# A change to a kernel

A Trainium2 kernel in raw Bass. Each change is traced through the code before it is run; then its result is given, and at the end why.

## The inputs

From the reference program:

~~~python
kernel_name = 'mk_decoder_preln_d1_seqx_r2_4a93a6'
~~~

The reference program's inputs, by name, type and shape:

~~~text
x: float32 [2, 1024, 512]
ctx_1024: float32 [2, 2048, 512]
mask_BxSxS2_if1: int32 [2, 1024, 2048]
L0_attn_Wq: float32 [1024, 512]
L0_attn_Wk: float32 [1024, 512]
L0_attn_Wv: float32 [1024, 512]
L0_attn_Wo: float32 [512, 1024]
L0_attn_bo: float32 [512]
L0_attn_q_scale: float32 [16, 1, 64]
L0_attn_k_scale: float32 [16, 1, 64]
L0_xattn_w_q: float32 [512, 512]
L0_xattn_w_k: float32 [512, 512]
L0_xattn_w_v: float32 [512, 512]
L0_xattn_w_o: float32 [512, 512]
L0_ffn_Win: float32 [512, 64]
L0_ffn_bin_: float32 [64]
L0_ffn_W1: float32 [64, 16]
L0_ffn_b1: float32 [64, 16]
L0_ffn_W2: float32 [64, 16]
L0_ffn_b2: float32 [64]
L0_ffn_Wout: float32 [64, 512]
L0_ffn_bout: float32 [512]
~~~

## The kernel

This version passes the check below. Parts that the changes do not touch are left out, as marked.

~~~python
from contextlib import ExitStack
import concourse.bass as bass
from concourse import mybir
P = 128
B, N, D = 2, 1024, 512
L = 2048
H, DH = 16, 64
DK = 32
INNER = H * DH
T = B * N
M, HID = 64, 16
LN_EPS = 1e-5
# ... lines 13 to 48 left out
def decoder_layer(nc, x, ctxT, mask, wqkv, wo_xwqT, bo, qk_scale, xwkvT, xwoT,
                  win, bin_, w1, b1, w2, b2, wout, bout, out):
    top = ExitStack()
    with top:
# ... lines 53 to 66 left out
        ident = top.enter_context(nc.sbuf_tensor("ident", [P, P], F32))
# ... lines 68 to 83 left out
        def parts(stack, name, chunks):
            return [stack.enter_context(nc.sbuf_tensor(f"{name}_{k}", [P, chunks, D], F32R)) for k in ("hi", "lo")]
# ... lines 86 to 92 left out
        ffn_tiles = [top.enter_context(nc.sbuf_tensor(name, shape, F32)) for name, shape in (
# ... lines 94 to 110 left out
        output_projection(nc, sem, "e", attn2T_dram, sum2_dram, rsum2_dram, xwo, None,
                          x1_dram, None, ident, ffn=(ffn_tiles, s_ffn, out))
def self_attention(nc, sem, x, wqkv, qk_scale, attnT_dram, sum1_dram, ident, ones, ones_block, s_const,
                   scratch, flags, flag):
    with ExitStack() as outer:
# ... lines 116 to 138 left out
        with ExitStack() as ctx:
# ... lines 140 to 157 left out
            s_xn, s_tr, s_hi, s_lo = sem("ln_xn"), sem("ln_tr"), sem("ln_hi"), sem("ln_lo")
# ... lines 159 to 187 left out
            def _(dve):
                def low(n):
                    dve.wait_ge(s_hi, n + 1)
                    dve.tensor_tensor(xnT_lo[:, :, n * P:(n + 1) * P],
                                      tp[:, n % NB, :].rearrange("p (c t) -> p c t", c=DC),
                                      xnT_hi[:, :, n * P:(n + 1) * P].bitcast(F32), ALU.subtract).then_inc(s_lo, 1)
# ... lines 194 to 204 left out
                for i in range(4):
# ... lines 206 to 208 left out
                    for n in range(4 * i, 4 * i + 4):
                        if n >= NB:
                            dve.wait_ge(s_tr, n - NB + 1)
                        dve.tensor_scalar(xn[:, n % NB, :], xt[:, n, :], mv[:, n, 0:1], rstd[:, n:n + 1],
                                          ALU.subtract, ALU.mult).then_inc(s_xn, 1)
# ... lines 214 to 217 left out
                dve.tensor_tensor(prod[:], both_scales[:, :, 0], both_scales[:, :, 1], ALU.mult).then_inc(s_prod, 1)
                dve.wait_ge(s_prod, 1)
                dve.tensor_tensor(prod2[:], prod[:], prod[:], ALU.mult).then_inc(s_prod, 1)
# ... lines 221 to 228 left out
            def _(pe):
                pe.wait_ge(s_const, CONSTS)
                for n in range(tiles):
                    pe.wait_ge(s_xn, n + 1)
                    if n >= NB:
                        pe.wait_ge(s_lo, n - NB + 1)
# ... lines 235 to 238 left out
            def _(act):
                act.wait_ge(s_const, CONSTS)
                act.activation(ones_block[:], blocks[:], ACT.Copy)
                for n in range(tiles):
# ... lines 243 to 245 left out
                    act.activation(xnT_hi[:, :, n * P:(n + 1) * P],
                                   tp[:, n % NB, :].rearrange("p (c t) -> p c t", c=DC), ACT.Copy).then_inc(s_hi, 1)
        with ExitStack() as inner:
# ... lines 249 to 275 left out
            s_hi = sem("a_hi")
            s_lo = sem("a_lo")
# ... lines 278 to 289 left out
            def _(sp):
                def duplicate(v, par, k):
                    cols = slice(k * HALF, (k + 1) * HALF)
                    sp.wait_ge(s_hi, 8 * v + 4 * k + 4)
                    sp.wait_ge(s_lo, 8 * v + 4 * k + 4)
# ... lines 295 to 345 left out
            def _(pe):
                def project(v, par, p, b, t, first=False):
                    m = m_ps[t % 2]
                    if t in (0, 1):
# ... lines 350 to 352 left out
                        if not first:
                            pe.wait_ge(s_lo, 8 * v)
# ... lines 355 to 360 left out
                    else:
                        pe.wait_ge(s_lo, 8 * v + 4)
# ... lines 363 to 376 left out
                def scores(u, par, j, first=False):
                    if j == 0:
                        pe.wait_ge(s_hi, 8 * u + 8)
                        pe.wait_ge(s_lo, 8 * u + 8)
# ... lines 381 to 402 left out
                def sums(u, par):
                    pe.wait_ge(s_acc, 14 * (u + 1))
                    if isinstance(u, int) and u >= 2 * PAIRS - 2:
                        pe.wait_ge(s_lo, 8 * 2 * PAIRS)
# ... lines 407 to 455 left out
            def _(act):
# ... lines 457 to 463 left out
                def high(v, par, p, k):
                    cols = slice(k * HALF, (k + 1) * HALF)
                    for i, st in enumerate((q_st, kh_st)):
                        act.wait_ge(s_tr, 4 * v + 2 * k + i + 1)
                        for h in range(2):
                            rows = slice(64 * h, 64 * h + 64)
                            act.activation(st[par][h][rows, cols], m_ps[i][rows, :], ACT.Copy,
                                           scale=scales[rows, i:i + 1]).then_inc(s_hi, 1)
# ... lines 472 to 488 left out
                def body(p, first, last):
                    for b in range(2):
# ... lines 491 to 494 left out
                        for j in range(1, TT):
                            exps(u, b, j, f0)
                            if nxt:
# ... lines 498 to 507 left out
                                if j == 6 and b == 0 and not last:
                                    act.wait_ge(s_proj, 8 * (u + 2))
                                    act.wait_ge(s_lo, 8 * (u + 2))
# ... lines 511 to 532 left out
            def _(dve):
# ... lines 534 to 539 left out
                def normalise(v, par, k):
# ... lines 541 to 545 left out
                    for t in range(2):
                        qk = qkv[par][:, 2 * k + t, 0:2 * P].rearrange("p (h d) -> p h d", d=DH)
                        last = dve.tensor_tensor(qk, qk,
                                                 rn[:, k % 2, 4 * t:4 * t + 4].unsqueeze(2).to_broadcast([P, 4, DH]),
                                                 ALU.mult)
                    last.then_inc(s_unit, 1)
                def low(v, par, p, k):
                    cols = slice(k * HALF, (k + 1) * HALF)
                    for i, (st, dst) in enumerate(((q_st, q_st), (kh_st, kl_st))):
                        for h in range(2):
                            rows = slice(64 * h, 64 * h + 64)
                            to = slice(64 - 64 * h, 128 - 64 * h) if i == 0 else rows
                            dve.wait_ge(s_hi, 8 * v + 4 * k + 2 * i + h + 1)
                            dve.scalar_tensor_tensor(out=dst[par][h][to, cols], in0=m_ps[i][rows, :],
                                                     scalar=scales[rows, i:i + 1],
                                                     in1=st[par][h][rows, cols].bitcast(F32),
                                                     op0=ALU.mult, op1=ALU.subtract).then_inc(s_lo, 1)
# ... lines 563 to 627 left out
def exact_inputs(nc, sem, xnT_hi, xnT_lo, wqkv, qk_scale, gq_dram, gk_dram, gv_dram, ident, flag):
    with ExitStack() as ctx:
# ... lines 630 to 695 left out
        def _(dve):
            taken = dve.value_load(flag, min_val=0, max_val=1)
            with dve.If(taken > 0):
                with dve.Fori(0, PAIRS) as p:
                    dve.wait_ge(s_whi, p + 1)
                    dve.tensor_tensor(w_lo[:], w_raw[:], w_hi[:].bitcast(F32), ALU.subtract).then_inc(s_wlo, 1)
                    with dve.Fori(0, B * TT) as t:
# ... lines 703 to 712 left out
                        dve.tensor_tensor(qk, qk, rn[:].unsqueeze(2).to_broadcast([P, 4, DH]), ALU.mult)\
# ... lines 714 to 732 left out
def exact_attention(nc, sem, tag, flag, G, HG, K, W, KT, scale, load_q, load_k, load_v, mask, store_o, store_sums, ones):
    with ExitStack() as ctx:
# ... lines 735 to 755 left out
        def s(name):
            return sem(tag + name)
# ... lines 758 to 768 left out
        def over_units(eng, work):
            for b in range(B):
                with eng.Fori(0, G) as g:
# ... lines 772 to 826 left out
        def _(dve):
            taken = dve.value_load(flag, min_val=0, max_val=1)
            with dve.If(taken > 0):
                def masked(step):
                    dve.wait_ge(s_sc, step + 1)
                    dve.tensor_scalar(logits[:], sc_ps[:], scale, None, ALU.mult).then_inc(s_v, 1)
# ... lines 833 to 837 left out
                    dve.tensor_scalar(penalty[:], keep[:], 1.0, 1e9, ALU.subtract, ALU.mult).then_inc(s_v, 1)
                    dve.tensor_tensor(kept[:], logits[:], keep[:], ALU.mult).then_inc(s_v, 1)
# ... lines 840 to 880 left out
def cross_flag(nc, ctx, sem, flag_data):
# ... lines 882 to 890 left out
    def vector(dve):
# ... lines 892 to 895 left out
        dve.tensor_tensor(prod[:], top_q[:], top_k[:], ALU.mult).then_inc(s_red, 1)
# ... lines 897 to 909 left out
def context_projections(nc, sem, ctxT, mask, xwkvT, k2_dram, v2_dram, ones_block, norm2_k, mask_min,
                        sum_dram, rsum_dram, ahead_dram, ahead):
    CH = L // HALF
    with ExitStack() as ctx:
# ... lines 914 to 925 left out
        CHUNKS = B * CH
        MP = mask_min.shape[1]
        mask_rows = mask.rearrange("b l t -> (b l t)").rearrange("(n i p v) -> i n p v", n=CHUNKS, i=MP, p=P)
        mask_sb = [sb(f"c_mask{i}", [P, B * L * N // (MP * CHUNKS * P)], mybir.dt.int32) for i in range(2)]
# ... lines 930 to 938 left out
        s_hi, s_lo = sem("c_hi"), sem("c_lo")
# ... lines 940 to 950 left out
        def _(sp):
# ... lines 952 to 965 left out
            with sp.Fori(0, CH) as jc:
                for b in range(B):
                    n = B * jc + b
                    sp.wait_ge(s_hi, n + 1)
                    sp.wait_ge(s_lo, n + 1)
# ... lines 971 to 978 left out
                    for g in range(GROUPS):
                        for i, part in enumerate((k_hi, k_lo)):
                            sp.dma_start(k2_dram[GROUPS * b + g, :, i, :, bass.ds(jc * HALF, HALF)],
                                         words(part[:, g, :])).then_inc(s_kst, 16)
# ... lines 983 to 992 left out
            for i in range(2):
                sp.wait_ge(s_mask[i], 16 * (MP // 2 * CHUNKS + 1))
            sp.wait_ge(s_rst, 16)
        @block.scalar
        def _(act):
# ... lines 998 to 1000 left out
            for i in range(2):
                act.wait_ge(s_w[i], 16)
                act.activation(w_hi[:, i], w_raw[:, i], ACT.Copy).then_inc(s_whi, 1)
                if i == 0:
                    act.wait_ge(s_raw[0], 16)
                    act.activation(c_hi[0][:], c_raw[0][:], ACT.Copy).then_inc(s_hi, 1)
            with act.Fori(0, CH) as jc:
                for b in range(B):
# ... lines 1009 to 1011 left out
                    act.activation(c_hi[1 - b][:], c_raw[1 - b][:], ACT.Copy).then_inc(s_hi, 1)
# ... lines 1013 to 1028 left out
        def _(dve):
# ... lines 1030 to 1034 left out
            for i in range(2):
                dve.wait_ge(s_whi, i + 1)
                dve.tensor_tensor(w_lo[:, i], w_raw[:, i], w_hi[:, i].bitcast(F32), ALU.subtract).then_inc(s_wlo, 1)
                if i == 0:
                    dve.wait_ge(s_hi, 1)
                    dve.tensor_tensor(c_lo[0][:], c_raw[0][:], c_hi[0][:].bitcast(F32), ALU.subtract).then_inc(s_lo, 1)
            dve.wait_ge(s_den, 16)
            dve.reciprocal(rden[:], den[:]).then_inc(s_rden, 1)
            with dve.Fori(0, CH) as jc:
                for b in range(B):
                    n = B * jc + b
                    dve.wait_ge(s_hi, n + 2)
                    dve.tensor_tensor(c_lo[1 - b][:], c_raw[1 - b][:], c_hi[1 - b][:].bitcast(F32),
                                      ALU.subtract).then_inc(s_lo, 1)
# ... lines 1049 to 1065 left out
        def _(pe):
# ... lines 1067 to 1069 left out
            with pe.Fori(0, CH) as jc:
                for b in range(B):
                    n = B * jc + b
                    pe.wait_ge(s_hi, n + 1)
                    pe.wait_ge(s_lo, n + 1)
# ... lines 1075 to 1267 left out
                                          ALU.add).then_inc(s_acc, 1)
                    else:
                        dve.wait_ge(s_acc, added(it, f, on_dve[on_dve.index(j) - 1], pair))
                        dve.tensor_tensor(acc[f][:, cols], acc[f][:, cols], probs[s % NP][:, cols],
                                          ALU.add).then_inc(s_acc, 1)
            def collect(it, f):
                dve.wait_ge(s_pv, STEPS * it + JT * (f + 1) + NP)
                dve.wait_ge(s_ost[f], 16 * (it + 1))
                dve.tensor_copy(o_sb[f][:], o_ps[:]).then_inc(s_osb, 1)
            def collect_sums(it, f):
                dve.wait_ge(s_den, NH * it + f + 1)
                dve.wait_ge(s_dst[f], 16 * (it + 1))
                dve.tensor_copy(den_sb[f][:], den_ps[:]).then_inc(s_dsb, 1)
            with dve.Fori(0, ITS) as it:
                for j in on_dve:
                    add(it, 0, j)
                collect(it, 0)
                add(it, 1, on_dve[0])
                collect_sums(it, 0)
                for j in on_dve[1:]:
                    add(it, 1, j)
                collect(it, 1)
                collect_sums(it, 1)
            dve.wait_ge(s_flag, 1)
def output_projection(nc, sem, tag, attn_dram, sum_dram, rsum_dram, w, bias, res_dram, keep_dram, ident, query=None, ffn=None):
    C, HP = rsum_dram.shape[1], rsum_dram.shape[2]
    W = P // HP
    CH = N // HALF
    CHUNKS = B * CH
    TC = HALF // P
    NY = 1 if ffn is None else 3
    with ExitStack() as ctx:
        def sb(name, shape, dt=F32):
            return ctx.enter_context(nc.sbuf_tensor(tag + name, shape, dt))
        w_hi, w_lo = w
        o_raw = sb("oraw", [P, C, HALF])
        r_bc = sb("rbc", [P, C, HALF])
        NO = 1 if ffn is None else 2
        o_hi = [sb(f"ohi{i}", [P, C, HALF], F32R) for i in range(NO)]
        o_lo = [sb(f"olo{i}", [P, C, HALF], F32R) for i in range(NO)]
        res = sb("res", [P, TC, D])
        y = sb("y", [P, NY, TC, D])
        xn = sb("xn", [P, TC, D])
        stats = sb("stats", [P, TC, 6])
        mv = sb("mv", [P, TC, 2])
        var = sb("var", [P, TC])
        rstd = sb("rstd", [P, TC])
        mhalf = sb("mhalf", [P, TC])
        xT_hi = sb("xThi", [P, DC, HALF], F32R)
        xT_lo = sb("xTlo", [P, DC, HALF], F32R)
        o_ps = [ctx.enter_context(nc.psum_tensor(f"{tag}o_ps{i}", [P, HALF], F32)) for i in range(TC)]
        t_ps = [ctx.enter_context(nc.psum_tensor(f"{tag}t_ps{i}", [P, HALF], F32)) for i in range(2)]
        z_ps = [ctx.enter_context(nc.psum_tensor(f"{tag}z_ps{i}", [P, HALF], F32)) for i in range(2)]
        if sum_dram is not None:
            den = sb("den", [P, SUMS])
            rden = sb("rden", [P, SUMS])
        if bias is not None:
            bias_bc = sb("bias", [P, D])
        if query is not None:
            (wq_hi, wq_lo), q2_dram, ones_block, norm2_q, ahead_dram, ahead = query
            ahead_raw = sb("ahead", [P, DC, D])
            q_hi = sb("qhi", [P, GROUPS, HALF], F32R)
            q_lo = sb("qlo", [P, GROUPS, HALF], F32R)
            q_sq = sb("qsq", [P, 2, HALF], F32R)
        else:
            (wi_raw, small, bin_sb, b2_sb, wo2, bout_bc), s_small, out = ffn
            HH = HID // 2
            NR = 4
            wi_hi = sb("wihi", [P, DC, P], F32R)
            wi_lo = sb("wilo", [P, DC, P], F32R)
            s_sb = sb("ssb", [P, HALF])
            relu = sb("relu", [P, NR, HALF])
            g_sb = sb("gsb", [P, 2, HALF])
            fin = sb("fin", [P, 2, D])
        turned = t_ps + z_ps
        def s(name):
            return sem(tag + "_" + name)
        s_den, s_rden, s_rst = s("den"), s("rden"), s("rst")
        s_bias, s_mhalf = s("bias"), s("mhalf")
        s_o = [s(f"o{i}") for i in range(2)]
        s_rb = [s(f"rb{i}") for i in range(2)]
        s_res = s("res")
        s_resb = s("resb")
        s_div, s_hi, s_lo = s("div"), s("hi"), s("lo")
        s_mm = s("mm")
        s_y, s_yst = s("y"), s("yst")
        s_st, s_ag, s_var, s_rstd = s("st"), s("ag"), s("var"), s("rstd")
        s_xn, s_tr, s_thi, s_tlo = s("xn"), s("tr"), s("thi"), s("tlo")
        s_z = s("z")
        if query is not None:
            s_qhi, s_qlo, s_qst = s("qhi"), s("qlo"), s("qst")
            s_ahead, s_ahi = s("ahead"), s("ahi")
            s_qsq, s_norm, s_top = s("qsq"), s("norm"), s("top")
        else:
            s_wi = s("wi")
            s_s, s_relu, s_g = s("s"), s("relu"), s("g")
            s_f, s_yb, s_fin, s_fst = s("f"), s("yb"), s("fin"), [s("fst0"), s("fst1")]
        block = ctx.enter_context(nc.Block())
        def part(k):
            return slice(k * HALF // 2, (k + 1) * HALF // 2)
        def tokens(dram, n):
            return dram[n // CH].rearrange("(c t q) d -> c q t d", q=P, t=TC)[n % CH]
        @block.sync
        def _(sp):
            def load_sums(n, k):
                for h in range(HP):
                    sp.dma_start(r_bc[h * W:(h + 1) * W, :, part(k)],
                                 rsum_dram[n // CH].rearrange("c h t -> h c t")[h]
                                 .rearrange("c (n t) -> c n t", n=2 * CH)[:, n % CH * 2 + k, :]
                                 .unsqueeze(0).to_broadcast([W, C, HALF // 2])).then_inc(s_rb[k], 16)
            def load_outputs(n, k):
                sp.dma_start(o_raw[:, :, part(k)], attn_dram[n // CH].rearrange("c q t -> q c t")
                             .rearrange("q c (n t) -> q c n t", n=2 * CH)[:, :, n % CH * 2 + k, :]).then_inc(s_o[k], 16)
            def store_queries(n):
                for g in range(GROUPS):
                    sp.wait_ge(s_qlo, GROUPS * n + g + 1)
                    for i, part in enumerate((q_hi, q_lo)):
                        sp.dma_start(q2_dram.rearrange("(b g) h s q t -> b g h s q t", g=GROUPS)
                                     [n // CH, g, :, i, :, n % CH * HALF:(n % CH + 1) * HALF],
                                     words(part[:, g, :])).then_inc(s_qst, 16)
            def store_result(n):
                for t in range(TC):
                    sp.wait_ge(s_fin, TC * n + t + 1)
                    sp.dma_start(tokens(out, n)[:, t, :], fin[:, t % 2, :]).then_inc(s_fst[t % 2], 16)
            if sum_dram is not None:
                sp.dma_start(den[:], by_partition(sum_dram)).then_inc(s_den, 16)
            load_outputs(0, 0)
            if sum_dram is not None:
                sp.wait_ge(s_rden, 1)
                sp.dma_start(by_partition(rsum_dram), rden[:]).then_inc(s_rst, 16)
                load_outputs(0, 1)
                sp.wait_ge(s_rst, 16)
                load_sums(0, 0)
                load_sums(0, 1)
                sp.dma_start(res[:], tokens(res_dram, 0)).then_inc(s_res, 16)
            else:
                load_sums(0, 0)
                load_outputs(0, 1)
                load_sums(0, 1)
                sp.dma_start(res[:], tokens(res_dram, 0)).then_inc(s_res, 16)
            if bias is not None:
                sp.dma_start(bias_bc[:], bias.partition_broadcast(P)).then_inc(s_bias, 16)
            if query is not None:
                sp.dma_start(ahead_raw[:], ahead_dram.rearrange("(c q) e -> q c e", q=P)).then_inc(s_ahead, 16)
            for n in range(CHUNKS + 2):
                if n + 1 < CHUNKS:
                    for k in range(2):
                        sp.wait_ge(s_div, 2 * n + k + 1)
                        load_sums(n + 1, k)
                        sp.wait_ge(s_lo, 2 * n + k + 1)
                        load_outputs(n + 1, k)
                if ffn is not None and n >= 2:
                    store_result(n - 2)
                if n < CHUNKS:
                    sp.wait_ge(s_y, TC * (n + 1))
                    if n + 1 < CHUNKS:
                        sp.dma_start(res[:], tokens(res_dram, n + 1)).then_inc(s_res, 16)
                    if keep_dram is not None:
                        sp.dma_start(tokens(keep_dram, n), y[:, 0]).then_inc(s_yst, 16)
                if query is not None and 1 <= n <= CHUNKS:
                    store_queries(n - 1)
            if keep_dram is not None:
                sp.wait_ge(s_yst, 16 * CHUNKS)
            if query is not None:
                sp.wait_ge(s_qst, 16 * 2 * GROUPS * CHUNKS)
# ... lines 1433 to 1438 stand in the diff
            pool.wait_ge(s_mhalf, 1)
            for n in range(CHUNKS):
                if bias is not None:
                    pool.wait_ge(s_bias, 16)
                    pool.wait_ge(s_res, 16 * (n + 1))
# ... lines 1444 to 1449 stand in the diff
                    pool.wait_ge(s_small, FFN_LOADS)
                    pool.wait_ge(s_rstd, n + 1)
                    pool.wait_ge(s_xn, TC * (n + 1))
                    pool.tensor_tensor(y[:, n % NY], y[:, n % NY], bout_bc[:].unsqueeze(1).to_broadcast([P, TC, D]),
                                       ALU.add).then_inc(s_yb, 1)
# ... lines 1455 to 1465 stand in the diff
                                  ALU.subtract)\
                    .then_inc(s_lo, 1)
            def residual(n, t):
                if t == 0:
                    if bias is not None:
                        dve.wait_ge(s_resb, n + 1)
                    else:
                        dve.wait_ge(s_res, 16 * (n + 1))
                    if keep_dram is not None and n >= 1:
                        dve.wait_ge(s_yst, 16 * n)
                    if n >= 1:
                        dve.wait_ge(s_xn, TC * n)
                    if ffn is not None and n >= NY:
                        dve.wait_ge(s_fin, TC * (n - NY + 1))
                dve.wait_ge(s_mm, TC * n + t + 1)
                dve.tensor_tensor(y[:, n % NY, t, :], o_ps[t][:], res[:, t, :], ALU.add).then_inc(s_y, 1)
                dve.wait_ge(s_y, TC * n + t + 1)
                dve.bn_stats(stats[:, t, :], y[:, n % NY, t, :]).then_inc(s_st, 1)
                dve.wait_ge(s_st, TC * n + t + 1)
                dve.bn_aggr(mv[:, t, :], stats[:, t, :]).then_inc(s_ag, 1)
            def variance(n):
                dve.wait_ge(s_ag, TC * (n + 1))
                dve.tensor_scalar(var[:], mv[:, :, 1], LN_EPS, None, ALU.add).then_inc(s_var, 1)
            def normalise(n):
                dve.wait_ge(s_rstd, n + 1)
                if n >= 1:
                    dve.wait_ge(s_tr, TC * n)
                for t in range(TC):
                    dve.tensor_scalar(xn[:, t, :], y[:, n % NY, t, :], mv[:, t, 0:1], rstd[:, t:t + 1],
                                      ALU.subtract, ALU.mult).then_inc(s_xn, 1)
            def low_transposed(n):
                for t in range(TC):
                    dve.wait_ge(s_thi, TC * n + t + 1)
                    cols = slice(t * P, (t + 1) * P)
                    dve.tensor_tensor(xT_lo[:, :, cols], turned[t][:].rearrange("p (c t) -> p c t", c=DC),
                                      xT_hi[:, :, cols].bitcast(F32), ALU.subtract).then_inc(s_tlo, 1)
            def low_queries(n, g):
                if g == 0 and n >= 1:
                    dve.wait_ge(s_qst, 16 * 2 * GROUPS * n)
                dve.wait_ge(s_qhi, GROUPS * n + g + 1)
                dve.tensor_tensor(q_lo[:, g, :], z_ps[g % 2][:], q_hi[:, g, :].bitcast(F32),
                                  ALU.subtract).then_inc(s_qlo, 1)
            def top_norm(n, g):
                dve.wait_ge(s_norm, GROUPS * n + g + 1)
                dve.tensor_reduce(norm2_q[:, n // CH, n % CH, g:g + 1], t_ps[g % 2][:], AX_X, ALU.max).then_inc(s_top, 1)
            def units_in(n):
                dve.wait_ge(s_small, FFN_LOADS)
                dve.wait_ge(s_z, n + 1)
                if n >= 1:
                    dve.wait_ge(s_relu, HH * n)
                dve.tensor_scalar(s_sb[:], z_ps[0][:], bin_sb[:, 0:1], None, ALU.add).then_inc(s_s, 1)
            def units_out(n):
                if n >= 2:
                    dve.wait_ge(s_f, TC * (n - 1))
                g = g_sb[:, n % 2, :]
                for j in range(HH):
                    dve.wait_ge(s_relu, HH * n + j + 1)
                    if j == 0:
                        dve.tensor_scalar(g, relu[:, 0, :], small[:, 2 * HH:2 * HH + 1], b2_sb[:, 0:1],
                                          ALU.mult, ALU.add).then_inc(s_g, 1)
                    else:
                        dve.wait_ge(s_g, HH * n + j)
                        dve.scalar_tensor_tensor(out=g, in0=relu[:, j % NR, :],
                                                 scalar=small[:, 2 * HH + j:2 * HH + j + 1], in1=g,
                                                 op0=ALU.mult, op1=ALU.add).then_inc(s_g, 1)
            def result(n, t):
                dve.wait_ge(s_yb, n + 1)
                dve.wait_ge(s_f, TC * n + t + 1)
                stores = n * TC // 2 + t // 2
                if stores:
                    dve.wait_ge(s_fst[t % 2], 16 * stores)
                dve.tensor_tensor(fin[:, t % 2, :], z_ps[(t + 1) % 2][:], y[:, n % NY, t, :], ALU.add)\
                    .then_inc(s_fin, 1)
            if sum_dram is not None:
# ... lines 1540 to 1546 stand in the diff
                dve.tensor_tensor(ahead[1][:], ahead_raw[:], words(ahead[0][:]), ALU.subtract)
            if ffn is not None:
                dve.wait_ge(s_wi, 1)
                dve.tensor_tensor(wi_lo[:], wi_raw[:], wi_hi[:].bitcast(F32), ALU.subtract).then_inc(s_wi, 1)
# ... lines 1551 to 1558 stand in the diff
                        if ffn is not None and t == 2 and n + 1 < CHUNKS:
                            low(n + 1, 0)
                            low(n + 1, 1)
                        if ffn is not None and n >= 2 and t >= 2:
                            result(n - 2, 2 * t - 4)
                            result(n - 2, 2 * t - 3)
                        if t == 0 and ffn is None and n >= 2:
                            top_norm(n - 2, 2)
                            top_norm(n - 2, 3)
                    variance(n)
                elif ffn is None:
                    for g in range(2, GROUPS):
                        top_norm(n - 2, g)
                elif n > CHUNKS:
                    for t in range(TC):
                        result(n - 2, t)
                if n == CHUNKS:
                    low_transposed(n - 1)
                if 1 <= n <= CHUNKS:
                    if ffn is None:
                        low_queries(n - 1, 0)
                    else:
                        units_in(n - 1)
                        if n == CHUNKS:
                            for t in range(TC):
                                result(n - 2, t)
                if ffn is None and n + 1 < CHUNKS:
                    low(n + 1, 0)
                    low(n + 1, 1)
                if 1 <= n <= CHUNKS:
                    if ffn is None:
                        for g in range(1, GROUPS):
                            low_queries(n - 1, g)
                    else:
                        if n < CHUNKS:
                            normalise(n)
                        units_out(n - 1)
                if n < CHUNKS and (ffn is None or n == 0):
                    normalise(n)
                if ffn is None and 1 <= n <= CHUNKS:
                    for g in range(2):
                        top_norm(n - 1, g)
        @block.scalar
        def _(act):
            def high(n):
                for k in range(2):
                    act.wait_ge(s_div, 2 * n + k + 1)
                    if n >= NO:
                        act.wait_ge(s_mm, TC * (n - NO + 1))
                    act.activation(o_hi[n % NO][:, :, part(k)], o_raw[:, :, part(k)], ACT.Copy).then_inc(s_hi, 1)
            def high_transposed(n):
                for t in range(TC):
                    act.wait_ge(s_tr, TC * n + t + 1)
                    act.activation(xT_hi[:, :, t * P:(t + 1) * P],
                                   turned[t][:].rearrange("p (c t) -> p c t", c=DC), ACT.Copy).then_inc(s_thi, 1)
            def high_queries(n):
                if n >= 1:
                    act.wait_ge(s_qst, 16 * 2 * GROUPS * n)
                for g in range(GROUPS):
                    act.wait_ge(s_z, GROUPS * n + g + 1)
                    act.activation(q_hi[:, g, :], z_ps[g % 2][:], ACT.Copy).then_inc(s_qhi, 1)
                    act.wait_ge(s_qhi, GROUPS * n + g + 1)
                    if GROUPS * n + g >= 2:
                        act.wait_ge(s_norm, GROUPS * n + g - 1)
                    act.activation(q_sq[:, g % 2, :], words(q_hi[:, g, :]), ACT.Square).then_inc(s_qsq, 1)
            def relus(n):
                act.wait_ge(s_s, n + 1)
                for j in range(HH):
                    if HH * n + j >= NR:
                        act.wait_ge(s_g, HH * n + j - NR + 1)
                    act.activation(relu[:, j % NR, :], s_sb[:], ACT.Relu, bias=small[:, HH + j:HH + j + 1],
                                   scale=small[:, j:j + 1]).then_inc(s_relu, 1)
            high(0)
            if query is not None:
                act.wait_ge(s_ahead, 16)
                act.activation(ahead[0][:], ahead_raw[:], ACT.Copy).then_inc(s_ahi, 1)
            if ffn is not None:
                act.wait_ge(s_small, FFN_LOADS)
                act.activation(wi_hi[:], wi_raw[:], ACT.Copy).then_inc(s_wi, 1)
            for n in range(CHUNKS + 1):
                if ffn is not None and n + 1 < CHUNKS:
                    high(n + 1)
                if n >= 1:
                    high_transposed(n - 1)
                if ffn is None and n + 1 < CHUNKS:
                    high(n + 1)
                if n >= 1:
                    if ffn is None:
                        high_queries(n - 1)
                    else:
                        relus(n - 1)
        @block.tensor
        def _(pe):
            def project(n, then):
                for t in range(TC):
                    if t % 2 == 0:
                        pe.wait_ge(s_hi, 2 * n + t // 2 + 1)
                        pe.wait_ge(s_lo, 2 * n + t // 2 + 1)
                    if n >= 1:
                        pe.wait_ge(s_y, TC * (n - 1) + t + 1)
                    tok = slice(t * P, (t + 1) * P)
                    for c in range(C):
                        pe.matmul(o_ps[t][:], o_hi[n % NO][:, c, tok], w_hi[:, c, :], start=(c == 0), stop=False)
                        pe.matmul(o_ps[t][:], o_hi[n % NO][:, c, tok], w_lo[:, c, :], start=False, stop=False)
                        last = pe.matmul(o_ps[t][:], o_lo[n % NO][:, c, tok], w_hi[:, c, :], start=False, stop=(c == C - 1))
                    last.then_inc(s_mm, 1)
                    if t == 0 and query is not None and n >= 2:
                        norm(n - 2, 2)
                        norm(n - 2, 3)
                    then(t)
            def transpose(n):
                if query is not None and n >= 1:
                    pe.wait_ge(s_top, GROUPS * n)
                for t in range(TC):
                    pe.wait_ge(s_xn, TC * n + t + 1)
                    if t < 2 and n >= 1:
                        pe.wait_ge(s_tlo, TC * n)
                    if t == 2 and n >= 1:
                        if query is not None:
                            pe.wait_ge(s_qlo, GROUPS * n)
                        else:
                            pe.wait_ge(s_s, n)
                            if n >= 2:
                                pe.wait_ge(s_fin, TC * (n - 1))
                    for c in range(DC):
                        last = pe.transpose(turned[t][:, c * P:(c + 1) * P], xn[:, t, c * P:(c + 1) * P], ident[:])
                    last.then_inc(s_tr, 1)
            def three(ps, a_hi, a_lo):
                for c in range(DC):
                    pe.matmul(ps, a_hi(c), xT_hi[:, c, :], start=(c == 0), stop=False)
# ... lines 1689 to 1705 left out
            def units(n):
# ... lines 1707 to 1709 left out
                done = n if n < CHUNKS - 1 else n - 1
# ... lines 1711 to 1713 left out
            def last_product(n, t):
                if t == 0:
                    pe.wait_ge(s_g, HH * (n + 1))
                    pe.wait_ge(s_tlo, TC * min(n + 2, CHUNKS))
                    pe.wait_ge(s_s, n + 1 if n + 2 < CHUNKS else CHUNKS)
# ... lines 1719 to 1722 left out
            for n in range(CHUNKS + 2):
                def then(t):
                    if t == 1 and 1 <= n <= CHUNKS:
                        transpose(n - 1)
                        if ffn is not None and n == CHUNKS:
                            units(n - 1)
                    if ffn is not None and n >= 2 and t >= 2:
                        last_product(n - 2, 2 * t - 4)
                        last_product(n - 2, 2 * t - 3)
                if n < CHUNKS:
# ... lines 1733 to 1739 left out
                if 1 <= n <= CHUNKS:
                    if ffn is None:
                        queries(n - 1)
                    elif n < CHUNKS:
# ... lines 1744 to 1774 left out
~~~

## The check

Each version is built for the chip and then run in the instruction-level simulator with its race detector on. The run must end, and the outputs must be finite and agree with the reference within bounds. A version can fail by a data race, a semaphore race, a deadlock, NaN or inf, wrong values, a read of memory that it has not written, or a refusal by the build. The simulator fills memory that was never written with NaN and refuses most reads of bytes that still belong to an earlier tile.

## Change 1, to the kernel above

~~~diff
--- before.py
+++ after.py
@@ -1433,6 +1433,11 @@
             else:
                 for i in range(2):
                     sp.wait_ge(s_fst[i], 8 * TC * CHUNKS)
+        def divide(eng, n, k):
+            eng.wait_ge(s_o[k], 16 * (n + 1))
+            eng.wait_ge(s_rb[k], 16 * HP * (n + 1))
+            eng.tensor_tensor(o_raw[:, :, part(k)], o_raw[:, :, part(k)], r_bc[:, :, part(k)], ALU.mult)\
+                .then_inc(s_div, 1)
         @block.gpsimd
         def _(pool):
             pool.memset(mhalf[:], -0.5).then_inc(s_mhalf, 1)
@@ -1444,6 +1449,10 @@
                     pool.tensor_tensor(res[:], res[:], bias_bc[:].unsqueeze(1).to_broadcast([P, TC, D]), ALU.add)\
                         .then_inc(s_resb, 1)
                     pool.wait_ge(s_resb, n + 1)
+                if n + 1 < CHUNKS:
+                    for k in range(2):
+                        divide(pool, n + 1, k)
+                        pool.wait_ge(s_div, 2 * (n + 1) + k + 1)
                 pool.wait_ge(s_var, n + 1)
                 pool.tensor_tensor(rstd[:], var[:], mhalf[:], ALU.pow).then_inc(s_rstd, 1)
                 if ffn is not None:
@@ -1455,11 +1464,6 @@
                     pool.wait_ge(s_yb, n + 1)
         @block.vector
         def _(dve):
-            def divide(n, k):
-                dve.wait_ge(s_o[k], 16 * (n + 1))
-                dve.wait_ge(s_rb[k], 16 * HP * (n + 1))
-                dve.tensor_tensor(o_raw[:, :, part(k)], o_raw[:, :, part(k)], r_bc[:, :, part(k)], ALU.mult)\
-                    .then_inc(s_div, 1)
             def low(n, k):
                 dve.wait_ge(s_hi, 2 * n + k + 1)
                 dve.tensor_tensor(o_lo[n % NO][:, :, part(k)], o_raw[:, :, part(k)], words(o_hi[n % NO][:, :, part(k)]),
@@ -1540,7 +1544,7 @@
                 dve.wait_ge(s_den, 16)
                 dve.reciprocal(rden[:], den[:]).then_inc(s_rden, 1)
             for k in range(2):
-                divide(0, k)
+                divide(dve, 0, k)
                 low(0, k)
             if query is not None:
                 dve.wait_ge(s_ahi, 1)
@@ -1551,8 +1555,6 @@
             for n in range(CHUNKS + 2):
                 if n < CHUNKS:
                     for t in range(TC):
-                        if n + 1 < CHUNKS and t - (2 if ffn is None else 0) in (0, 1):
-                            divide(n + 1, t % 2)
                         residual(n, t)
                         if t == 1 and n >= 1:
                             low_transposed(n - 1)
~~~

### Trace

1. The diff, in order.
 - Hunk 1: `divide(eng, n, k)` becomes a shared helper. It touches `o_raw`, `r_bc` and semaphores `s_o[k]`, `s_rb[k]`, `s_div`.
 - Hunk 2: GpSimd gains `divide(pool, n + 1, k)` for k = 0, 1 in each trip with `n + 1 < CHUNKS`. Each is followed by `pool.wait_ge(s_div, 2 * (n + 1) + k + 1)`, and both stand before the `s_var` wait.
 - Hunk 3: the VectorE-local `divide` is removed.
 - Hunk 4: the prologue calls `divide(dve, 0, k)`, so chunk 0 stays on VectorE.
 - Hunk 5: the VectorE calls for chunks 1 and up, inside the `t` loop, are removed.
 No buffer, bank or shape changes.

2. Operand legality. `o_raw` and `r_bc` come from `sb(...)`, so both are fp32 in SBUF, `[P, C, HALF]`. The new GpSimd instruction multiplies equal slices `[:, :, part(k)]` in place. The Trainium skill's GPSIMD page bars that engine from PSUM, and no PSUM operand appears. An elementwise multiply there is slower, but legal. This closes.

3. Does the later placement close a cycle? With `N` = 1024 and four chunks (`HALF` = 512, as `TC` = 4 and the `t` indices suggest), GpSimd trip 0 needs `s_o[k] >= 32` and `s_rb[k] >= 32*HP`.
 - SP trip 0 issues those loads after `s_div >= k+1` and `s_lo >= k+1`. Both come from the VectorE prologue. GpSimd then raises `s_div` to 3 and 4, and only afterwards waits for `s_var >= 1`.
 - Without ffn, VectorE trip 0 does the residuals, `variance(0)`, `low(1, 0)`, `low(1, 1)`, `normalise(0)`. `low(1, ·)` needs `s_hi` 3 and 4. ScalarE gives those after `s_div` 3 and 4 and `s_mm >= 4`. GpSimd has done the divisions by then, so nothing in this chain waits on `rstd`.
 - With ffn, `low(1, ·)` stands at t == 2 of trip 0, before `variance(0)`. GpSimd divides chunk 1 before its wait on `s_var`, so this also moves.

4. Middle trip, n = 1. `divide(pool, 2, k)` needs SP trip 1, which waits for `s_div` 3, 4 and `s_lo` 3, 4. These come from GpSimd trip 0 and VectorE trip 0. Before that, SP trip 0 waits for `s_y >= 4`, from the residuals of trip 0. With ffn, GpSimd also waits at the end of trip 0 for `s_xn >= 4`, raised by `normalise(0)` in VectorE trip 0. That does not require chunk 2. At n = 2 SP has already passed `store_queries(0)` in its trip 1. That needs `s_qlo` 1..4 from VectorE trip 1, whose `low(2, ·)` needs GpSimd trip 1, already served. At n = 3 no division is issued. No cycle appears in the printed lines.

5. Data ordering of a moved division in steady state. GpSimd writes `o_raw` part k for chunk n+1 after the DMA count on `s_o[k]`. The DMA was issued after `s_lo >= 2n+k+1`, and `low(n, k)` itself waits for `s_hi`, so both readers of the old data are finished. The write reaches ScalarE through `s_div`, and VectorE's `low` through `s_hi`. `r_bc` is refilled only after `s_div`. All this holds provided that each `s_div` value identifies one particular division.

6. Does it? Formerly every `s_div` increment came from VectorE, a strict FIFO engine, so value v meant the v-th division. Now increments 1 and 2 are VectorE's and 3 onward are meant to be GpSimd's. The question is whether GpSimd's first increment is ordered after VectorE's second.
 - VectorE prologue: `divide(dve, 0, 0)`, `low(0, 0)`, `divide(dve, 0, 1)`, `low(0, 1)`.
 - SP trip 0, k = 0: `sp.wait_ge(s_div, 1)`, `load_sums(1, 0)`, `sp.wait_ge(s_lo, 1)`, `load_outputs(1, 0)`. Neither wait involves part 1 of chunk 0.
 - GpSimd: `divide(pool, 1, 0)` waits for `s_o[0] >= 32` and `s_rb[0] >= 32*HP`. Both semaphores belong to part 0, and their second loads were issued in the k = 0 lines above.
 The chain reaching GpSimd therefore contains `divide(dve, 0, 0)` and `low(0, 0)`, but not `divide(dve, 0, 1)`.

7. Could another GpSimd wait order it? Before the division, trip 0 has `s_mhalf >= 1` and, with a bias, `s_bias`, `s_res >= 16` and `s_resb >= 1`. The first `res` load is issued after the part 1 loads without waiting for their completion, and it waits on no VectorE division. So `s_res` does not imply `divide(dve, 0, 1)`. The `s_var` wait stands after the divisions. In the final ffn call there is no bias, so even those waits are absent. Nothing orders the two increments.

8. The schedule this permits: `s_div` = 1 after `divide(dve, 0, 0)`. VectorE finishes `low(0, 0)` and then waits on `s_o[1] >= 16` or `s_rb[1] >= 16*HP`, or is still executing its second division. SP has loaded part 0 of chunk 1. GpSimd executes `divide(pool, 1, 0)`, and `s_div` becomes 2. Two waits can be met by that increment:
 - `act.wait_ge(s_div, 2)` in `high(0)`, k = 1, which then rounds an undivided `o_raw[:, :, part(1)]`;
 - `sp.wait_ge(s_div, 2)` in SP trip 0, k = 1, which then issues `load_sums(1, 1)` over `r_bc` part 1, still read by `divide(dve, 0, 1)`.
 On a usual timing the DMA takes longer than the VectorE operation and the numbers may come out right. That is timing, not a semaphore order.

9. Does the new `pool.wait_ge(s_div, 3)` close it? It comes after the GpSimd increment. Reaching 3 needs both VectorE increments plus GpSimd's own, so it orders `divide(pool, 1, 1)` and everything later. It does nothing for the first GpSimd increment. The exposure is exactly VectorE's increment 2 against GpSimd's first, in each call to `output_projection`.

10. Weighing. Engine legality, deadlock and steady-state data reuse close. The remaining fault is the handover of `s_div` between engines: a wait for 2 can be met by either VectorE's `divide(dve, 0, 1)` or GpSimd's `divide(pool, 1, 0)`. The possible data races on `o_raw` and `r_bc` follow only from that ambiguity, so the semaphore race ranks first. The forecast is that the race detector reports a semaphore race on `s_div`.

Verdict before the run: it fails with a semaphore race (chance of passing: 12 in 100).

### Result

The version failed with a semaphore race.

~~~text
SemaphoreRace: Pool (I-7476) increments semaphore 138:b_div from 2 to 3 and is not ordered after SP (I-7381)'s wait for it >= 2, which can be met by DVE (I-7527) (incremented it to 2) and also by this update: on hardware the wait may pass after either.
~~~

## Trying a fix

Steps 6 to 9 found this: Pool I-7476 is `divide(pool, 1, 0)`, DVE I-7527 is `divide(dve, 0, 1)`, and SP I-7381 waits for `b_div` >= 2. The repair must order Pool's first increment after DVE's second; a Pool wait for 2 before the divisions supplies it.

~~~diff
--- before.py
+++ after.py
@@ -1451,4 +1451,5 @@
                     pool.wait_ge(s_resb, n + 1)
                 if n + 1 < CHUNKS:
+                    pool.wait_ge(s_div, 2 * (n + 1))
                     for k in range(2):
                         divide(pool, n + 1, k)
~~~

In trip 0 the new wait for 2 can be met only by both VectorE increments, so every GpSimd increment follows those that the SP and ScalarE waits count. Later trips already hold their count. The new risk is a deadlock, but the VectorE prologue needs only its loads and ScalarE's `high(0)`, neither of which needs GpSimd. A second race on `o_raw` or `r_bc` is possible, yet the reload waits cover both; passing is likely. Chance of passing: 88 in 100.

The patched version passed the check.

The run confirms that one Pool wait for 2 removes the race and brings no deadlock; the patched version was not run on a chip. It cures the fault and gives up only the overlap of Pool's first division with `divide(dve, 0, 1)`. "Must" is too strong: giving each engine its own semaphore also serves. "Only its loads and ScalarE's `high(0)`" omits `dve.wait_ge(s_ahi, 1)` and `dve.wait_ge(s_wi, 1)`; both stand after `divide(dve, 0, 1)`, so the count of 2 does not need them.

## Why change 1 failed

The message reports a breach of this rule: a wait that either of two updates can meet is a race, unless the update it does not count is ordered after the wait or after the increments it does count. Before the change, all increments came from VectorE's FIFO queue.

A chip could be harmed (not run). If Pool increments first, SP may refill `r_bc` part 1 too early, and Activation may copy undivided `o_raw`.

The trace in hindsight. Steps 6 to 9 decided it, and they hold: of VectorE's divisions, Pool's first increment depends only on that of part 0, and the wait that follows it comes too late. Step 8 followed the order in which Pool makes 2. The message shows the timing that step 8 called usual, and reports the same missing order. Steps 3 and 4 used `HALF` = 512 and four `GROUPS`, whose definitions are left out; the verdict does not need them. The arguments of call `b` are left out, so the text does not show whether it has a bias; the result shows that none of the waits named in step 7 gives the order there. The patched version lacks the data races that step 8 derived, since Pool now waits for 2 before its first division and that count can be met only by VectorE.

To carry over. When some trips of an operation move to another engine but keep the same completion semaphore, check that the new engine's first increment is ordered after the old engine's last one, or after every wait that it could otherwise meet; a wait placed after the new increment comes too late. Otherwise put a wait for the old engine's last value before it, or give each engine its own semaphore.
